# A change to a kernel

A Trainium2 kernel in Tile for eight cores. Each change is traced through the code before it is run; then its result is given, and at the end why.

## The inputs

From the reference program:

~~~python
kernel_name = 'mk_xattn_ffn_d1_seqx_r4_cf60b7'
~~~

The reference program's inputs, by name, type and shape, before any split over the cores:

~~~text
x: bfloat16 [16, 112, 256]
ctx_1024: bfloat16 [16, 375, 256]
L0_xattn_Wq: bfloat16 [256, 256]
L0_xattn_bq: bfloat16 [256]
L0_xattn_Wk: bfloat16 [256, 256]
L0_xattn_bk: bfloat16 [256]
L0_xattn_Wv: bfloat16 [256, 256]
L0_xattn_bv: bfloat16 [256]
L0_ffn_weight: bfloat16 [256, 256]
L0_ffn_gamma: bfloat16 [256]
L0_ffn_beta: bfloat16 [256]
~~~

## The kernel

This version passes the check below.

~~~python
import concourse.bass as bass
import numpy as np
import concourse.tile as tile
from concourse import mybir
from concourse.libnrt import (
    PhysicalAddress,
    get_dma_mask_from_physical,
    logical_to_physical_core_id,
)
F32 = mybir.dt.float32
BF = mybir.dt.bfloat16
HF = mybir.dt.float16
ALU = mybir.AluOpType
ACTF = mybir.ActivationFunctionType
AX = mybir.AxisListType
ET = mybir.EngineType
NB, S, D, T = 2, 112, 256, 375
TP, TC = 125, 3
EPS = 1e-5
ROUND = 1536.0
CORES = ("core_a", "core_b", "hbm")
HALF = ((0, 56), (56, 112))
def input_shard_spec():
    return {
        "x": (CORES, None, None),
        "ctx_1024": (CORES, None, None),
    }
def kernel(tc, ins, outs):
    with (
        tc.tile_pool(name="sb", bufs=1) as sb,
        tc.tile_pool(name="ps", bufs=1, space=bass.MemoryType.PSUM) as ps,
        tc.manual_schedule(engines={ET.PE, ET.Activation, ET.DVE, ET.Pool, ET.SP}),
    ):
        body(tc, ins, outs[0], sb, ps)
def body(tc, ins, out, sb, psum):
    nc = tc.nc
    x, ctx = ins["x"], ins["ctx_1024"]
    V, A, G, P, SP = nc.vector, nc.scalar, nc.gpsimd, nc.tensor, nc.sync
    def st(shape, dt, name):
        return sb.tile(shape, dt, name=name)
    xs = st([S, NB, D], BF, "xs")
    SP.dma_start(out=xs[:], in_=x.rearrange("b s d -> s b d"))
    wq = st([128, 2, D], BF, "wq")
    SP.dma_start(out=wq[:], in_=ins["L0_xattn_Wq"].rearrange("(p c) d -> p c d", c=2))
    wk = st([128, 2, D], BF, "wk")
    SP.dma_start(out=wk[:], in_=ins["L0_xattn_Wk"].rearrange("(p c) d -> p c d", c=2))
    cx = [st([TP, TC, D], BF, f"cx{b}") for b in range(NB)]
    SP.dma_start(out=cx[0][:], in_=ctx[0].rearrange("(p c) d -> p c d", c=TC))
    bq = st([128, 2], BF, "bq")
    SP.dma_start(out=bq[:], in_=ins["L0_xattn_bq"].rearrange("(p c) -> p c", c=2))
    wf = st([128, 2, D], BF, "wf")
    SP.dma_start(out=wf[:], in_=ins["L0_ffn_weight"].rearrange("(c p) d -> p c d", c=2))
    wv = st([128, 2, D], BF, "wv")
    SP.dma_start(out=wv[:], in_=ins["L0_xattn_Wv"].rearrange("(c p) d -> p c d", c=2))
    SP.dma_start(out=cx[1][:], in_=ctx[1].rearrange("(p c) d -> p c d", c=TC))
    rows = []
    for n in ("L0_xattn_bv", "L0_ffn_gamma", "L0_ffn_beta"):
        r = st([S, D], BF, n)
        SP.dma_start(out=r[:], in_=ins[n][:].unsqueeze(0).broadcast_to([S, D]))
        rows.append(r)
    bv, gam, bet = rows
    pid = SP.partition_id()
    A.preload_act_table_set("natural_log_exp_and_others")
    ones = st([128, 128], F32, "ones")
    V.memset(ones[:], 1.0)
    idf = st([128, 128], F32, "idf")
    V.memset(idf[:], 1.0)
    G.affine_select(out=idf[:], in_=idf[:], compare_op=ALU.is_equal, fill=0.0, base=0, pattern=[[-1, 128]], channel_multiplier=1)
    negr = st([128, S], HF, "negr")
    V.memset(negr[:], -ROUND)
    oneb = st([128, 1], BF, "oneb")
    V.memset(oneb[:], 1.0)
    sgn = st([128, 2, 2], BF, "sgn")
    for i, v in enumerate((-1.0, 1.0, 2.0, -2.0)):
        V.memset(sgn[:, i // 2, i % 2:i % 2 + 1], v)
    oneh = st([128, 1], HF, "oneh")
    V.memset(oneh[:], 1.0)
    r127 = st([1, 128], F32, "r127")
    V.memset(r127[:], 1.0 / 127.0)
    hi = float(np.float16(1.0 / 127.0))
    part = [st([1, 128], HF, f"part{i}") for i in range(2)]
    V.memset(part[0][:], hi)
    V.memset(part[1][:], 1.0 / 127.0 - hi)
    flr = st([1, 1], F32, "flr")
    V.memset(flr[:], 1e-8)
    mall = st([1, 16], HF, "mall")
    cst = st([128, 2], F32, "cst")
    V.memset(cst[:, 0:1], EPS)
    V.memset(cst[:, 1:2], EPS * EPS)
    thr = st([128, 128], F32, "thr")
    V.memset(thr[:], 0.7 / (D * D))
    idh = st([128, 128], HF, "idh")
    V.tensor_copy(out=idh[:], in_=idf[:])
    idb = st([128, 128], BF, "idb")
    V.tensor_copy(out=idb[:], in_=idf[:])
    def bank(i, shape, dt=F32):
        return psum.tile(shape, dt, name=f"bank{i}")
    def dummies(t, n):
        for _ in range(n):
            P.matmul(t, ones[:].bitcast(BF)[:, 0:128], ones[:].bitcast(BF), start=True, stop=True)
    dummies(bank(0, [128, 256])[:], 12)
    pM = [bank(1 + c, [128, D]) for c in range(2)]
    for c in range(2):
        for k in range(2):
            P.matmul(pM[c][:], wq[:, k, c * 128:(c + 1) * 128], wk[:, k], start=(k == 0), stop=(k == 1))
    psb = bank(7, [128, 512])
    st1 = [st([S, 6], F32, f"st1{b}") for b in range(NB)]
    mv1 = [st([S, 2], F32, f"mv1{b}") for b in range(NB)]
    ln1 = [st([S, 1], F32, f"ln1{b}") for b in range(NB)]
    r1 = [st([S, 1], F32, f"r1{b}") for b in range(NB)]
    xn = [st([S, D], HF, f"xn{b}") for b in range(NB)]
    xT = st([128, NB, 2, S], HF, "xT")
    M = [st([128, D], HF, f"M{c}") for c in range(2)]
    pxT = [bank(3 + b, [128, 2, S], HF) for b in range(NB)]
    def xstats(b):
        V.bn_stats(out=st1[b][:], in_=xs[:, b])
        V.bn_aggr(out=mv1[b][:], in_=st1[b][:])
        A.activation(out=ln1[b][:], in_=mv1[b][:, 1:2], func=ACTF.Ln, scale=1.0, bias=cst[:S, 0:1])
        A.activation(out=r1[b][:], in_=ln1[b][:], func=ACTF.Exp, scale=-0.5)
    def xnorm(b):
        V.tensor_scalar(out=xn[b][:], in0=xs[:, b], scalar1=mv1[b][:, 0:1], scalar2=r1[b][:], op0=ALU.subtract, op1=ALU.mult)
        for c in range(2):
            P.transpose(pxT[b][:, c], xn[b][:, c * 128:(c + 1) * 128], idh[:S, :S])
    xstats(0)
    xstats(1)
    xnorm(0)
    for c in range(2):
        for k in range(2):
            P.matmul(psb[:, c:c + 1], wk[:, k, c * 128:(c + 1) * 128], bq[:, k:k + 1], start=(k == 0), stop=(k == 1))
    A.copy(out=M[0][:], in_=pM[0][:])
    pc0 = [bank(5 + k, [128, TC, 128], BF) for k in range(2)]
    cT = [[st([128, TC, TP], HF, f"cT{b}{k}") for k in range(2)] for b in range(NB)]
    def ctxT(b, k, p):
        for c in range(TC):
            P.transpose(p[:, c, :TP], cx[b][:, c, k * 128:(k + 1) * 128], idb[:TP, :TP])
    def pc_evac(b, k, p, eng):
        if eng is A:
            A.copy(out=cT[b][k][:], in_=p[:, :, :TP])
        else:
            eng.tensor_copy(out=cT[b][k][:], in_=p[:, :, :TP])
    ctxT(0, 0, pc0[0])
    xnorm(1)
    A.copy(out=M[1][:], in_=pM[1][:])
    V.tensor_copy(out=xT[:, 0], in_=pxT[0][:])
    cb = st([128, 2], F32, "cb")
    V.tensor_copy(out=cb[:], in_=psb[:, 0:2])
    pc_evac(0, 0, pc0[0], A)
    V.tensor_copy(out=xT[:, 1], in_=pxT[1][:])
    pq = [bank(2 * b, [128, 2, S]) for b in range(NB)]
    qT = [st([128, 2, S], HF, f"qT{b}") for b in range(NB)]
    def queries(b):
        for c in range(2):
            for k in range(2):
                P.matmul(pq[b][:, c], M[k][:, c * 128:(c + 1) * 128], xT[:, b, k], start=(k == 0), stop=(k == 1))
    queries(0)
    ctxT(0, 1, pc0[1])
    V.tensor_tensor(out=qT[0][:], in0=pq[0][:], in1=cb[:].unsqueeze(2).broadcast_to([128, 2, S]), op=ALU.add)
    pc_evac(0, 1, pc0[1], V)
    pw = bank(1, [128, 2, D], BF)
    for k in range(2):
        for c in range(2):
            P.transpose(pw[:, k, c * 128:(c + 1) * 128], wv[:, c, k * 128:(k + 1) * 128], idb[:])
    queries(1)
    pc1 = [bank(3 + k, [128, TC, 128], BF) for k in range(2)]
    ctxT(1, 0, pc1[0])
    pr = [st([S, T], HF, f"P{b}") for b in range(NB)]
    nm = [st([S, 1], F32, f"nm{b}") for b in range(NB)]
    sm = [st([S, 1], F32, f"sm{b}") for b in range(NB)]
    rs = [st([S, 1], F32, f"rs{b}") for b in range(NB)]
    def scores(b, ps):
        for k in range(2):
            P.matmul(ps[:], qT[b][:, k], cT[b][k][:].rearrange("p c t -> p (c t)"), start=(k == 0), stop=(k == 1))
            if b == 1 and k == 0:
                P.matmul(psb[:, 6:8], thr[:], asum[:], start=True, stop=True)
    def rowmax(b, ps):
        V.tensor_reduce(out=nm[b][:], in_=ps[:], axis=AX.X, op=ALU.max, negate=True)
    def softmax(b, ps):
        A.activation(out=pr[b][:], in_=ps[:], func=ACTF.Exp, bias=nm[b][:], scale=1.0, accum_out=sm[b][:])
    wf1 = wf[:].rearrange("p c d -> p (c d)")
    rel = st([128, 2 * D], BF, "rel")
    G.tensor_scalar(out=rel[:], in0=wf1, scalar1=0.0, scalar2=None, op0=ALU.max)
    ps0 = bank(5, [S, T])
    scores(0, ps0)
    ctxT(1, 1, pc1[1])
    for j in range(8):
        P.matmul(psb[:, 4:6], (wf1, rel)[j // 4][:, j % 4 * 128:(j % 4 + 1) * 128], sgn[:, j // 4], start=(j == 0), stop=(j == 7))
    pc_evac(1, 0, pc1[0], V)
    wvT = st([128, 2, D], HF, "wvT")
    A.copy(out=wvT[:], in_=pw[:])
    for c in range(2):
        A.activation(out=qT[1][:, c], in_=pq[1][:, c], func=ACTF.Identity, bias=cb[:, c:c + 1])
    asum = st([128, 2], F32, "asum")
    A.copy(out=asum[:], in_=psb[:, 4:6])
    rowmax(0, ps0)
    pc_evac(1, 1, pc1[1], V)
    softmax(0, ps0)
    xb = st([S, NB, D], F32, "xb")
    for b in range(NB):
        G.tensor_tensor(out=xb[:, b], in0=xs[:, b], in1=bv[:], op=ALU.add)
    vv = [[st([TP, D], HF, f"v{b}{c}") for c in range(TC)] for b in range(NB)]
    def vmm(b, c, i):
        pv = bank(i, [TP, D])
        for k in range(2):
            P.matmul(pv[:], cT[b][k][:, c], wvT[:, k], start=(k == 0), stop=(k == 1))
        return pv
    def v_evac(b, c, pv, eng):
        if eng is A:
            A.copy(out=vv[b][c][:], in_=pv[:])
        else:
            eng.tensor_copy(out=vv[b][c][:], in_=pv[:])
    neg = st([128, 2 * D], HF, "neg")
    pos = st([128, 2 * D], HF, "pos")
    tw = st([128, 2 * D], HF, "tw")
    wt = st([128, 2 * D], BF, "wt")
    def probsT(b, i):
        pP = bank(i, [TP, TC, S], HF)
        for c in range(TC):
            P.transpose(pP[:, c], pr[b][:, c * TP:(c + 1) * TP], idh[:S, :S])
        return pP
    def attend(b, i):
        pa = bank(i, [S, D])
        for c in range(TC):
            P.matmul(pa[:], PT[b][:, c], vv[b][c][:], start=(c == 0), stop=(c == TC - 1))
        return pa
    pv00 = vmm(0, 0, 0)
    pv01 = vmm(0, 1, 1)
    ps1 = bank(6, [S, T])
    scores(1, ps1)
    pv02 = vmm(0, 2, 2)
    v_evac(0, 0, pv00, V)
    rowmax(1, ps1)
    v_evac(0, 1, pv01, A)
    dl = st([128, 1], F32, "dl")
    A.copy(out=dl[:], in_=psb[:, 6:7])
    G.tensor_scalar(out=pos[:], in0=wf1, scalar1=dl[:], scalar2=None, op0=ALU.is_gt)
    v_evac(0, 2, pv02, A)
    PT = [st([TP, TC, S], HF, f"PT{b}") for b in range(NB)]
    pP0 = probsT(0, 4)
    V.tensor_copy(out=PT[0][:], in_=pP0[:])
    V.reciprocal(out=rs[0][:], in_=sm[0][:])
    softmax(1, ps1)
    pv10 = vmm(1, 0, 3)
    pv11 = vmm(1, 1, 0)
    pv12 = vmm(1, 2, 1)
    pa0 = attend(0, 5)
    v_evac(1, 0, pv10, V)
    V.tensor_scalar(out=neg[:], in0=wf1, scalar1=psb[:, 7:8], scalar2=None, op0=ALU.is_lt)
    V.reciprocal(out=rs[1][:], in_=sm[1][:])
    G.tensor_tensor(out=tw[:], in0=pos[:], in1=neg[:], op=ALU.subtract)
    G.tensor_tensor(out=wt[:], in0=wf1, in1=tw[:], op=ALU.mult)
    v_evac(1, 1, pv11, A)
    v_evac(1, 2, pv12, A)
    pP1 = probsT(1, 2)
    A.copy(out=PT[1][:], in_=pP1[:])
    gb = st([128, 2, 2], F32, "gb")
    for i, r in enumerate((gam, bet)):
        for c in range(2):
            P.matmul(psb[:, 20 + 2 * i + c:21 + 2 * i + c], r[:, c * 128:(c + 1) * 128], idb[:S, 0:1], start=True, stop=True)
    A.copy(out=gb[:].rearrange("p i c -> p (i c)"), in_=psb[:, 20:24])
    pa1 = attend(1, 6)
    dummies(bank(3, [128, 256])[:], 4)
    x1 = [st([S, D], F32, f"x1{b}") for b in range(NB)]
    st2 = [st([S, 6], F32, f"st2{b}") for b in range(NB)]
    mv2 = [st([S, 2], F32, f"mv2{b}") for b in range(NB)]
    ln2 = [st([S, 1], F32, f"ln2{b}") for b in range(NB)]
    r2 = [st([S, 1], F32, f"r2{b}") for b in range(NB)]
    t1 = st([S, D], F32, "t1")
    z0 = st([S, D], HF, "z0")
    nmr = st([S, 1], F32, "nmr")
    y1 = st([S, D], HF, "y1")
    am = [st([128, 1], HF, f"am{b}") for b in range(NB)]
    yT = [st([128, 2, S], HF, f"yT{b}") for b in range(NB)]
    def resid(b, pa):
        V.scalar_tensor_tensor(out=x1[b][:], in0=pa[:], scalar=rs[b][:], in1=xb[:, b], op0=ALU.mult, op1=ALU.add)
        if b == 1:
            V.tensor_scalar(out=nmr[:], in0=mv2[0][:, 0:1], scalar1=r2[0][:], scalar2=-1.0, op0=ALU.mult, op1=ALU.mult)
        V.bn_stats(out=st2[b][:], in_=x1[b][:])
    def rstd(b):
        V.bn_aggr(out=mv2[b][:], in_=st2[b][:])
        A.activation(out=ln2[b][:], in_=mv2[b][:, 1:2], func=ACTF.Ln, scale=1.0 + EPS, bias=cst[:S, 1:2])
        A.activation(out=r2[b][:], in_=ln2[b][:], func=ACTF.Exp, scale=-0.5)
    resid(0, pa0)
    rstd(0)
    resid(1, pa1)
    A.activation(out=z0[:], in_=x1[0][:], func=ACTF.Identity, bias=nmr[:], scale=r2[0][:])
    for j in range(8):
        P.matmul(psb[:, 9:10], (pos, neg)[j // 4][:, j % 4 * 128:(j % 4 + 1) * 128], oneh[:], start=(j == 0), stop=(j == 7))
    pz = bank(4, [128, 2, S], HF)
    for c in range(2):
        P.transpose(pz[:, c], z0[:, c * 128:(c + 1) * 128], idh[:S, :S])
    ptw = bank(1, [128, 2, D], HF)
    for k in range(2):
        for c in range(2):
            P.transpose(ptw[:, k, c * 128:(c + 1) * 128], tw[:, c * D + k * 128:c * D + (k + 1) * 128], idh[:])
    dummies(bank(3, [128, 256])[:], 7)
    rstd(1)
    V.scalar_tensor_tensor(out=t1[:], in0=x1[1][:], scalar=mv2[1][:, 0:1], in1=gam[:], op0=ALU.subtract, op1=ALU.mult)
    for c in range(2):
        A.activation(out=yT[0][:, c], in_=pz[:, c], func=ACTF.Identity, bias=gb[:, 1, c:c + 1], scale=gb[:, 0, c:c + 1])
    V.scalar_tensor_tensor(out=y1[:], in0=t1[:], scalar=r2[1][:], in1=bet[:], op0=ALU.mult, op1=ALU.add)
    V.tensor_reduce(out=am[1][:S], in_=y1[:], axis=AX.X, op=ALU.max, apply_absolute_value=True)
    V.tensor_reduce(out=am[0][:], in_=yT[0][:], axis=AX.XY, op=ALU.max, apply_absolute_value=True)
    m1 = st([1, 2], HF, "m1")
    pm1 = bank(0, [1, S], HF)
    P.transpose(pm1[:], am[1][:S], idh[:S, :S])
    V.tensor_reduce(out=m1[:, 0:1], in_=pm1[:], axis=AX.X, op=ALU.max)
    pm0 = bank(5, [1, 128], HF)
    P.transpose(pm0[:], am[0][:], idh[:])
    V.tensor_reduce(out=m1[:, 1:2], in_=pm0[:], axis=AX.X, op=ALU.max)
    x2 = st([S, NB, D], BF, "x2")
    every = st([S, NB, 8, D], BF, "every")
    with tc.collective(replica_groups=[list(range(8))], shared_outs=[mall[:], every[:]], sems=5) as cc:
        inc = cc.remote_dma_broadcast_einops(mall[:], m1[:], remote_sem=cc.sems[0], repeat="R p f -> S p (R f)")
        cc.wait_inc(cc.sems[0], inc, acquire=[mall[:]])
        twT = st([128, 2, D], HF, "twT")
        A.copy(out=twT[:], in_=ptw[:])
        for j in range(4):
            P.matmul(psb[:, 8:9], wt[:, j * 128:(j + 1) * 128], oneb[:], start=(j == 0), stop=(j == 3))
        sums = st([128, 2], F32, "sums")
        V.tensor_copy(out=sums[:], in_=psb[:, 8:10])
        py = bank(2, [128, 2, S], HF)
        for c in range(2):
            P.transpose(py[:, c], y1[:, c * 128:(c + 1) * 128], idh[:S, :S])
        V.tensor_copy(out=yT[1][:], in_=py[:])
        po = [bank(3 + b, [S, D]) for b in range(NB)]
        for k in range(2):
            P.matmul(po[0][:], negr[:], twT[:, k], start=(k == 0), stop=False)
        P.matmul(psb[:, 256:258], ones[:], sums[:], start=True, stop=True)
        for k in range(2):
            P.matmul(po[1][:], negr[:], twT[:, k], start=(k == 0), stop=False)
        al = st([128, 3], F32, "al")
        V.tensor_scalar(out=al[:, 0:1], in0=psb[:, 257:258], scalar1=1.0, scalar2=None, op0=ALU.max)
        V.reciprocal(out=al[:, 1:2], in_=al[:, 0:1])
        V.tensor_tensor(out=al[:, 2:3], in0=al[:, 1:2], in1=psb[:, 256:257], op=ALU.mult)
        pg = bank(0, [128, 17])
        P.matmul(pg[:, 16:17], r127[:], flr[:], start=True, stop=True)
        for i in range(2):
            P.matmul(pg[:, 0:16], part[i][:], mall[:], start=(i == 0), stop=(i == 1))
        g = st([128, 3], F32, "g")
        V.tensor_reduce(out=g[:, 0:1], in_=pg[:], axis=AX.X, op=ALU.max)
        V.reciprocal(out=g[:, 2:3], in_=g[:, 0:1])
        q0 = [st([128, 2, S], HF, f"q0{b}") for b in range(NB)]
        q = [st([128, 2, S], HF, f"q{b}") for b in range(NB)]
        for b in range(NB):
            parts = (slice(0, 1), slice(1, 2)) if b == 0 else (slice(0, 2),)
            for p in parts:
                V.tensor_scalar(out=q0[b][:, p], in0=yT[b][:, p], scalar1=g[:, 2:3], scalar2=ROUND, op0=ALU.mult, op1=ALU.add)
            for p in parts:
                V.tensor_scalar(out=q[b][:, p], in0=q0[b][:, p], scalar1=ROUND + 127.0, scalar2=ROUND - 127.0, op0=ALU.min, op1=ALU.max)
            if b == 0:
                V.tensor_tensor(out=g[:, 1:2], in0=g[:, 0:1], in1=al[:, 2:3], op=ALU.mult)
            for k in range(2):
                P.matmul(po[b][:], q[b][:, k], twT[:, k], start=False, stop=(k == 1))
        for b in range(NB):
            V.scalar_tensor_tensor(out=x2[:, b], in0=po[b][:], scalar=g[:S, 1:2], in1=x1[b][:], op0=ALU.mult, op1=ALU.add)
        for arm in tc.SwitchCoreId([ET.Pool]):
            rank = arm.logical % 8
            base = arm.logical - rank
            dst = logical_to_physical_core_id(base, arm.node_id_4)
            pa_ = PhysicalAddress.from_phys(dst, node_id=arm.node_id_4)
            if rank == 0:
                total = 0
                for r in range(1, 8):
                    src = logical_to_physical_core_id(base + r, arm.node_id_4)
                    total += get_dma_mask_from_physical(src, dst).bit_count()
                for j in range(4):
                    b, (lo, hi) = j // 2, HALF[j % 2]
                    cc.wait_inc(cc.sems[1 + j], total, acquire=[every[lo:hi, b]])
            else:
                for j in range(4):
                    b, (lo, hi) = j // 2, HALF[j % 2]
                    cc.remote_dma(
                        every[lo:hi, b, rank], x2[lo:hi, b], remote_sem=cc.sems[1 + j],
                        pid=pa_.pnc, routing_id=pa_.rid,
                        dma_engine_mask=get_dma_mask_from_physical(arm.pa.phys, dst),
                    )
    ov = out.rearrange("(r b) s d -> s b r d", r=8)
    SP.dma_start(out=ov[:, :, 0], in_=x2[:], cond=(pid == 0))
    for j in range(4):
        b, (lo, hi) = j // 2, HALF[j % 2]
        SP.dma_start(out=ov[lo:hi, b, 1:8], in_=every[lo:hi, b, 1:8], cond=(pid == 0))
~~~

## The check

Each version is built for the chip and then run in the instruction-level simulator with its race detector on. The run must end, and the outputs must be finite and agree with the reference within bounds. A version can fail by a data race, a semaphore race, a deadlock, NaN or inf, wrong values, a read of memory that it has not written, or a refusal by the build. The simulator fills memory that was never written with NaN and refuses most reads of bytes that still belong to an earlier tile. Tile gives a tile its slot at its first write; tiles of one tag take their slots in the order in which the code first writes them, while other ready work may be reordered; a deadlock over slots is found when the kernel is built.

## Change 1, to the kernel above

~~~diff
--- before.py
+++ after.py
@@ -230,9 +230,10 @@
     v_evac(0, 0, pv00, V)
     rowmax(1, ps1)
     v_evac(0, 1, pv01, A)
-    dl = st([128, 1], F32, "dl")
-    A.copy(out=dl[:], in_=psb[:, 6:7])
-    G.tensor_scalar(out=pos[:], in0=wf1, scalar1=dl[:], scalar2=None, op0=ALU.is_gt)
+    dl = st([128, 2], F32, "dl")
+    A.copy(out=dl[:], in_=psb[:, 6:8])
+    G.tensor_scalar(out=pos[:], in0=wf1, scalar1=dl[:, 0:1], scalar2=None, op0=ALU.is_gt)
+    G.tensor_scalar(out=neg[:], in0=wf1, scalar1=dl[:, 1:2], scalar2=None, op0=ALU.is_lt)
     v_evac(0, 2, pv02, A)
     PT = [st([TP, TC, S], HF, f"PT{b}") for b in range(NB)]
     pP0 = probsT(0, 4)
@@ -244,36 +245,30 @@
     pv12 = vmm(1, 2, 1)
     pa0 = attend(0, 5)
     v_evac(1, 0, pv10, V)
-    V.tensor_scalar(out=neg[:], in0=wf1, scalar1=psb[:, 7:8], scalar2=None, op0=ALU.is_lt)
     V.reciprocal(out=rs[1][:], in_=sm[1][:])
     G.tensor_tensor(out=tw[:], in0=pos[:], in1=neg[:], op=ALU.subtract)
     G.tensor_tensor(out=wt[:], in0=wf1, in1=tw[:], op=ALU.mult)
     v_evac(1, 1, pv11, A)
     v_evac(1, 2, pv12, A)
-    pP1 = probsT(1, 2)
-    A.copy(out=PT[1][:], in_=pP1[:])
-    gb = st([128, 2, 2], F32, "gb")
-    for i, r in enumerate((gam, bet)):
-        for c in range(2):
-            P.matmul(psb[:, 20 + 2 * i + c:21 + 2 * i + c], r[:, c * 128:(c + 1) * 128], idb[:S, 0:1], start=True, stop=True)
-    A.copy(out=gb[:].rearrange("p i c -> p (i c)"), in_=psb[:, 20:24])
-    pa1 = attend(1, 6)
-    dummies(bank(3, [128, 256])[:], 4)
-    x1 = [st([S, D], F32, f"x1{b}") for b in range(NB)]
+    pP1 = bank(2, [TP, 2, S], HF)
+    pP2 = bank(4, [TP, S], HF)
+    for c in range(TC):
+        P.transpose(pP1[:, c] if c < 2 else pP2[:], pr[1][:, c * TP:(c + 1) * TP], idh[:S, :S])
+    A.copy(out=PT[1][:, 0:2], in_=pP1[:, 0:2])
+    x1 = [st([S, D], HF, f"x1{b}") for b in range(NB)]
     st2 = [st([S, 6], F32, f"st2{b}") for b in range(NB)]
     mv2 = [st([S, 2], F32, f"mv2{b}") for b in range(NB)]
     ln2 = [st([S, 1], F32, f"ln2{b}") for b in range(NB)]
     r2 = [st([S, 1], F32, f"r2{b}") for b in range(NB)]
     t1 = st([S, D], F32, "t1")
     z0 = st([S, D], HF, "z0")
-    nmr = st([S, 1], F32, "nmr")
     y1 = st([S, D], HF, "y1")
     am = [st([128, 1], HF, f"am{b}") for b in range(NB)]
     yT = [st([128, 2, S], HF, f"yT{b}") for b in range(NB)]
     def resid(b, pa):
         V.scalar_tensor_tensor(out=x1[b][:], in0=pa[:], scalar=rs[b][:], in1=xb[:, b], op0=ALU.mult, op1=ALU.add)
-        if b == 1:
-            V.tensor_scalar(out=nmr[:], in0=mv2[0][:, 0:1], scalar1=r2[0][:], scalar2=-1.0, op0=ALU.mult, op1=ALU.mult)
+        if b == 0:
+            V.tensor_copy(out=PT[1][:, 2], in_=pP2[:])
         V.bn_stats(out=st2[b][:], in_=x1[b][:])
     def rstd(b):
         V.bn_aggr(out=mv2[b][:], in_=st2[b][:])
@@ -281,19 +276,26 @@
         A.activation(out=r2[b][:], in_=ln2[b][:], func=ACTF.Exp, scale=-0.5)
     resid(0, pa0)
     rstd(0)
+    pa1 = attend(1, 6)
+    gb = st([128, 2, 2], F32, "gb")
+    for i, r in enumerate((gam, bet)):
+        for c in range(2):
+            P.matmul(psb[:, 20 + 2 * i + c:21 + 2 * i + c], r[:, c * 128:(c + 1) * 128], idb[:S, 0:1], start=True, stop=True)
+    A.copy(out=gb[:].rearrange("p i c -> p (i c)"), in_=psb[:, 20:24])
+    dummies(bank(3, [128, 256])[:], 6)
     resid(1, pa1)
-    A.activation(out=z0[:], in_=x1[0][:], func=ACTF.Identity, bias=nmr[:], scale=r2[0][:])
+    rstd(1)
+    V.tensor_scalar(out=z0[:], in0=x1[0][:], scalar1=mv2[0][:, 0:1], scalar2=r2[0][:], op0=ALU.subtract, op1=ALU.mult)
+    pz = bank(2, [128, 2, S], HF)
+    for c in range(2):
+        P.transpose(pz[:, c], z0[:, c * 128:(c + 1) * 128], idh[:S, :S])
     for j in range(8):
         P.matmul(psb[:, 9:10], (pos, neg)[j // 4][:, j % 4 * 128:(j % 4 + 1) * 128], oneh[:], start=(j == 0), stop=(j == 7))
-    pz = bank(4, [128, 2, S], HF)
-    for c in range(2):
-        P.transpose(pz[:, c], z0[:, c * 128:(c + 1) * 128], idh[:S, :S])
     ptw = bank(1, [128, 2, D], HF)
     for k in range(2):
         for c in range(2):
             P.transpose(ptw[:, k, c * 128:(c + 1) * 128], tw[:, c * D + k * 128:c * D + (k + 1) * 128], idh[:])
-    dummies(bank(3, [128, 256])[:], 7)
-    rstd(1)
+    dummies(bank(3, [128, 256])[:], 3)
     V.scalar_tensor_tensor(out=t1[:], in0=x1[1][:], scalar=mv2[1][:, 0:1], in1=gam[:], op0=ALU.subtract, op1=ALU.mult)
     for c in range(2):
         A.activation(out=yT[0][:, c], in_=pz[:, c], func=ACTF.Identity, bias=gb[:, 1, c:c + 1], scale=gb[:, 0, c:c + 1])
@@ -318,7 +320,7 @@
             P.matmul(psb[:, 8:9], wt[:, j * 128:(j + 1) * 128], oneb[:], start=(j == 0), stop=(j == 3))
         sums = st([128, 2], F32, "sums")
         V.tensor_copy(out=sums[:], in_=psb[:, 8:10])
-        py = bank(2, [128, 2, S], HF)
+        py = bank(6, [128, 2, S], HF)
         for c in range(2):
             P.transpose(py[:, c], y1[:, c * 128:(c + 1) * 128], idh[:S, :S])
         V.tensor_copy(out=yT[1][:], in_=py[:])
~~~

### Trace

1. The diff in order.
 - Hunk 1: `dl` grows to [128, 2] F32 and copies `psb[:, 6:8]`. `neg` moves to Pool with `dl[:, 1:2]` as its scalar.
 - Hunk 2a: the Vector `neg` on `psb[:, 7:8]` goes. `probsT(1, 2)` becomes `pP1` [125, 2, 112] HF in bank 2 plus `pP2` [125, 112] HF in bank 4. Activation copies `PT[1][:, 0:2]`; the `gb` matmuls, `attend(1, 6)` and four dummies leave this place.
 - Hunk 2b: `x1` becomes HF, `nmr` goes, and `resid(0)` gains the Vector copy of `PT[1][:, 2]`.
 - Hunk 3: after `rstd(0)` come `attend(1, 6)`, `gb`, six dummies in bank 3, `resid(1)`, `rstd(1)`, `z0` on Vector, and `pz` in bank 2 ahead of the `psb[:, 9:10]` group. Three dummies replace seven.
 - Hunk 4: `py` moves from bank 2 to bank 6.

2. Does `dl` hold the right threshold in column 1? `P.matmul(psb[:, 6:8], thr[:], asum[:], ...)` is issued inside `scores(1, ps1)`, which precedes the copy. The weights in `sgn` are (-1, 1) for `wf1` and (2, -2) for `rel`. Column 0 is thus 2·sum(relu) − sum(w) = sum|w|, and column 1 is its negative. Therefore `dl[:, 1:2]` is the value formerly read at `psb[:, 7:8]`, and both columns are in SBUF.

3. Is the Pool instruction legal? The Trainium skill's PSUM page says GpSimd cannot touch PSUM. The new operand is `dl` in SBUF and `wf1` is SBUF, so the rule is met. Dtypes match the existing `pos` instruction: BF in, HF out, F32 scalar. `neg` is written before `tw` reads it, on the same Pool queue. That queue does not by itself guarantee completion between instructions, but `neg` is a tracked tile, so Tile adds any needed wait; each Q7 core also reads only its own partitions here. The later readers in `(pos, neg)[j // 4]` are on the tensor engine and get tracked waits too.

4. Shapes of the split transpose. For c = 0 and c = 1 the input is `pr[1][:, 0:125]` and `[:, 125:250]`, [112, 125], giving [125, 112] in `pP1[:, c]`. For c = 2 columns 250 to 375 go to `pP2[:]`, [125, 112]. Rows of 112 halves are 224 bytes, even and 4-byte aligned, so each transpose pair fills an aligned word. `pP1` uses 448 bytes of bank 2, `pP2` 224 of bank 4. All read elements are written.

5. Bank 2 and bank 4 occupancy. Bank 2 runs `pq[1]`, `pv02`, `pP1`, `pz`. `pv02` is evacuated by `v_evac(0, 2, pv02, A)` before `pP1`; `pP1` is read only by `A.copy(out=PT[1][:, 0:2], ...)`, emitted before `pz`. Bank 4 runs `pc1[1]`, `pP0`, `pP2`, `po[1]`. `pP0` is read by `V.tensor_copy(out=PT[0][:], ...)`, emitted earlier; `pP2` is read in `resid(0)`, before `po[1]`. Every last reader stands before the next first write.

6. Bank 6 and bank 3. Bank 6 runs `ps1`, `pa1`, `py`. `ps1` is finished by `softmax(1, ps1)`, on which the transposes of `pr[1]` already depend. `pa1` is read by `resid(1, pa1)`, before `py`. Bank 3 runs `pv10`, dummies, dummies, `po[0]`; `v_evac(1, 0, pv10, V)` stands ahead of the first dummies. The dummy tiles are never read.

7. Can the moved `attend(1, 6)` close a cycle? With manual schedules, each engine follows code order.
 - Tensor: `pP1`/`pP2` transposes, `attend(1, 6)`, `gb`, six dummies, `pz`, column 9 group, `ptw`, three dummies.
 - Vector: `x1[0]` from `pa0`, copy of `pP2`, `bn_stats`, `bn_aggr` 0, `x1[1]`, `bn_stats`, `bn_aggr` 1, `z0`, `t1`, `y1`.
 - Activation: `PT[1][:, 0:2]`, Ln/Exp 0, `gb` copy, Ln/Exp 1, `yT[0]`.

 `pa0` was issued before the transposes, so Vector reaches the `pP2` copy. That frees chunk 2 of `attend`, which frees `x1[1]`. `z0` needs Exp 0, already behind `bn_aggr` 0. The `pz` transposes need `z0`, and `yT[0]` needs `pz`. Every wait points backward in code order; no cycle appears.

8. Does `attend(1, 6)` read a missing part of `PT[1]`? Its chunks 0 and 1 come from the Activation copy; chunk 2 comes from `V.tensor_copy(out=PT[1][:, 2], in_=pP2[:])`. That copy runs only under `if b == 0`, and `resid(0, pa0)` is called before `attend(1, 6)`. All three slices are written in code order first. Tracked cross-engine reads supply the waits.

9. Bank 7 and has_written bits. The `gb` matmuls are four single groups at columns 20 to 23 with `start=True, stop=True`; they finish before the j loop for column 9 begins. The TensorE queue writes PSUM in issue order, so no accumulation group is open when another `start` clears bits. Column 9's data survives the later column 8 group, since clearing touches bits only. With the `psb[:, 7:8]` Vector read gone, nothing still needs column 7 after `dl`.

10. What does removing `nmr` change? The old `z0` was r·x + (−m·r); the new one is (x − m)·r with F32 pointers `mv2[0][:, 0:1]` and `r2[0][:]`, the form used by `xnorm`. It is the same value, and no printed line still names `nmr`. `gb` is created before `yT[0]` uses it.

11. Does HF `x1` damage values? VectorE computes in FP32 internally, so only the stored residual is rounded, to about 2^-11 relative. The final `x2` is BF, which is coarser, and `z0` and `y1` were already HF. A few quantised activations may move by one step, as HF `y1` already allows. `bn_stats` still outputs F32, and there is no new low-precision accumulation. Overflow would need magnitudes near 65504, unlikely after a normalised attention plus residual; input magnitudes are not printed.

12. Collective code is unchanged apart from `py`; `m1`, `mall`, `every` and their semaphore counts are as before. `x1` as `in1` in HF beside F32 PSUM is a mixed-dtype form like `in1=gam[:]` in BF. SBUF use shrinks overall.

13. Weighing: no step leads to a fault. The riskiest new access is `attend(1, 6)` reading `PT[1][:, 2]`, filled by a different engine through bank 4; the copy inside `resid(0, pa0)`, ahead of the call, closes it. The remaining doubt is HF rounding of `x1` against unprinted bounds. The forecast is that the version passes.

Verdict before the run: it passes the check (chance of passing: 90 in 100).

### Result

The version passed the check.

## Why change 1 passed

A near version read memory that it had not written, or went out of bounds:

~~~text
concourse.bass_interp.WorkerFailure: Worker process crashed during simulation: 1 (exit code 1), 2 (exit code 1), 3 (exit code 1), 4 (exit code 1), 5 (exit code 1), 6 (exit code 1), 7 (exit code 1), 8 (exit code 1)
Worker 1 raised RuntimeError: Attempt to read data for sbuf tensor PT1_326 (id: 76) accessed memory that's uninitialized
(The other workers' errors are in this exception's `raised`, and on stderr.)
~~~

From that version to this one:

~~~diff
--- before.py
+++ after.py
@@ -256,11 +256,4 @@
         P.transpose(pP1[:, c] if c < 2 else pP2[:], pr[1][:, c * TP:(c + 1) * TP], idh[:S, :S])
     A.copy(out=PT[1][:, 0:2], in_=pP1[:, 0:2])
-    pa1 = attend(1, 6)
-    gb = st([128, 2, 2], F32, "gb")
-    for i, r in enumerate((gam, bet)):
-        for c in range(2):
-            P.matmul(psb[:, 20 + 2 * i + c:21 + 2 * i + c], r[:, c * 128:(c + 1) * 128], idb[:S, 0:1], start=True, stop=True)
-    A.copy(out=gb[:].rearrange("p i c -> p (i c)"), in_=psb[:, 20:24])
-    dummies(bank(3, [128, 256])[:], 6)
     x1 = [st([S, D], HF, f"x1{b}") for b in range(NB)]
     st2 = [st([S, 6], F32, f"st2{b}") for b in range(NB)]
@@ -284,4 +277,11 @@
     resid(0, pa0)
     rstd(0)
+    pa1 = attend(1, 6)
+    gb = st([128, 2, 2], F32, "gb")
+    for i, r in enumerate((gam, bet)):
+        for c in range(2):
+            P.matmul(psb[:, 20 + 2 * i + c:21 + 2 * i + c], r[:, c * 128:(c + 1) * 128], idb[:S, 0:1], start=True, stop=True)
+    A.copy(out=gb[:].rearrange("p i c -> p (i c)"), in_=psb[:, 20:24])
+    dummies(bank(3, [128, 256])[:], 6)
     resid(1, pa1)
     rstd(1)
~~~

The easiest place to break was the third slice of `PT[1]`. The change splits its evacuation: Activation writes `PT[1][:, 0:2]`, while Vector writes `PT[1][:, 2]` only inside `resid`, under `if b == 0`. `attend(1, 6)` reads all three slices through `PT[b][:, c]`.

What keeps it right is emission order: `resid(0, pa0)` stands before `pa1 = attend(1, 6)`. The read is traced after the write, so Tile finds the dependency and makes TensorE wait for the Vector copy.

The near version put `pa1 = attend(1, 6)` straight after the Activation copy, before `resid(0, pa0)`. No write of slice 2 had been traced yet, so no dependency could make the read wait for it. The message names `PT1_326` and says the access hit memory that is uninitialized. The slice is `[:, 2]`: the other two are written by the line just above, and no line before the call writes the third. The `gb` and `dummies` lines moved with the call, but the message does not concern them.

The deciding rule comes from the code and the language's access tracking: a read depends only on writes traced before it. The message bears out the consequence: the near version read memory never written.

On a chip. No chip run of this version is shown, and a pass in the simulator leaves that open.

The trace in hindsight. Step 8 decided it: it asks whether `attend(1, 6)` "read[s] a missing part of `PT[1]`" and closes on `resid(0, pa0)` being called before `attend(1, 6)`. Step 13 names the same access as the riskiest.

The bank lists in steps 5 and 6 are incomplete: they leave out `pM[1]` in bank 2, `pxT[1]` in bank 4, `pc0[1]` in bank 6, and `pxT[0]` and `pc1[0]` in bank 3. Each of these is read out before the next tile of its bank is written, so the conclusions stand.

The pass settles step 13's doubt about HF `x1` against unprinted bounds, for these inputs. Step 11's claim on magnitudes near 65504 rested on a guess, since the inputs are not printed.

To carry over. When a buffer's evacuation is split between engines and one part is placed inside a helper, check that the helper's call stands before the first read of that part in code order, because Tile makes a read wait only for writes traced before it.
